# A change to a kernel

A Trainium2 kernel in raw Bass. Each change is traced through the code before it is run; then its result is given, and at the end why.

## The inputs

From the reference program:

~~~python
kernel_name = 'mk_adaln_d1_jaxref_r8_e971c3'
~~~

The reference program's inputs, by name, type and shape:

~~~text
L0_attn_x: float32 [1, 2048, 256]
L0_attn_w_qa: float32 [256, 96]
L0_attn_q_a_norm_w: float32 [96]
L0_attn_w_qb: float32 [96, 3072]
L0_attn_w_kva: float32 [256, 128]
L0_attn_kv_a_norm_w: float32 [64]
L0_attn_w_kvb: float32 [64, 4096]
L0_attn_w_o: float32 [2048, 256]
L0_ffn_w_gate: float32 [256, 8]
L0_ffn_wi_0: float32 [8, 256, 128]
L0_ffn_wi_1: float32 [8, 256, 128]
L0_ffn_wo: float32 [8, 128, 256]
L0_c: float32 [1, 256]
L0_wmod: float32 [256, 1536]
~~~

## The kernel

This version passes the check below. Parts that the changes do not touch are left out, as marked.

~~~python
import math
from contextlib import ExitStack
import numpy as np
import concourse.bass as bass
import concourse.mybir as mybir
F32 = mybir.dt.float32
F32R = mybir.dt.float32r
BF16 = mybir.dt.bfloat16
F16 = mybir.dt.float16
U32 = mybir.dt.uint32
ACT = mybir.ActivationFunctionType
ALU = mybir.AluOpType
AXX = mybir.AxisListType.X
P = 128
S, D = 2048, 256
H, QL, KVL = 16, 96, 64
DN, DR, DV = 128, 64, 128
E, M = 8, 128
NT = S // P
NP = H // 2
KD = D // P
BT = 4
NB = NT // BT
BW = BT * P
SCALE = 1.0 / math.sqrt(DN + DR)
LN_EPS, RMS_EPS = 1e-5, 1e-6
# ... lines 27 to 32 left out
FIRST = []
# ... lines 34 to 37 left out
NC = len(CHUNKS)
FIRST.append(NC)
S_RING, P_RING, PT_RING, MX_RING = 5, 8, 5, 8
# ... lines 41 to 65 left out
    turn, at = divmod(s - FIRST[1], NC)
# ... lines 67 to 81 left out
def adaln_block_kernel(nc, x, w_qa, q_norm, w_qb, w_kva, kv_norm, w_kvb, w_o, w_gate, wi_0, wi_1, wo, c, wmod,
                       cos_t, sin_t, cos_k, sin_k, out):
    stack = ExitStack()
    def sb(scope, name, shape, dt=F32):
        return scope.enter_context(nc.sbuf_tensor(name, shape, dt))
    def sem(name):
        return stack.enter_context(nc.semaphore(name))
    with stack:
        bank = [stack.enter_context(nc.psum_tensor(f"bank{n}", [P, BW], F32)) for n in range(8)]
        lat = sb(stack, "lat", [P, NT, H * KVL])
        w_vo = sb(stack, "w_vo", [P, NP, D])
        rowsum = sb(stack, "rowsum", [P, NT, H + 2, 4])
        ident = sb(stack, "ident", [P, P])
        gates = sb(stack, "gates", [P, 2, D])
        modc = sb(stack, "modc", [P, 4, KD])
        neg_half = sb(stack, "neg_half", [P, 2 * BT])
        turnstile = sb(stack, "turnstile", [P, 1])
# ... lines 99 to 110 left out
        wq_dram = nc.dram_tensor("wq_parts", (2, NP + 1, QL, 3 * P), F32, kind="Internal").ap()
# ... lines 112 to 115 left out
def prepare(nc, sb, sem, k):
    bank, lat, ident, modc, gates, neg_half = k["bank"], k["lat"], k["ident"], k["modc"], k["gates"], k["neg_half"]
    turnstile = k["turnstile"]
    w_vo, wq_dram, values, ident16, mask16 = k["w_vo"], k["wq_dram"], k["values"], k["ident16"], k["mask16"]
    kt = [(k["kt_a_hi"], k["kt_a_lo"]), (k["kt_b_hi"], k["kt_b_lo"]), (k["ql_hi"], k["ql_lo"])]
    with ExitStack() as own:
        flat = lat[:, :, :].rearrange("p t n -> p (t n)")
# ... lines 123 to 130 left out
        xs = sb(own, "xs", [P, NT, D])
# ... lines 132 to 142 left out
        stats = sb(own, "stats", [P, BT, 6])
        mv = sb(own, "mv", [P, BT, 2])
        rstd = sb(own, "rstd", [P, BT])
# ... lines 146 to 151 left out
        xn = xn_place[:, 0:BT * D].rearrange("p (t n) -> p t n", t=BT)
        qn = xn_place[:, BT * D:BT * (D + QL)].rearrange("p (t n) -> p t n", t=BT)
        ht = ht_place.rearrange("p (k n) -> p k n", k=KD)
# ... lines 155 to 178 left out
        for at, hd in ((KVL, 0), (P, 1)):
            moves += [(at, 0, even[:, :, hd], 1.0), (at, 1, odd[:, :, hd], 1.0)]
        for at, hd in ((2 * P, 1), (2 * P + DR, 0)):
# ... lines 182 to 190 left out
        with nc.Block() as block:
# ... lines 192 to 359 left out
            def _(pe):
# ... lines 361 to 388 left out
                for g in range(2):
                    for j in range(8):
                        last = pe.matmul(bank[g][0:QL, j * KVL:j * KVL + KVL], wqb_t[:, 8 * g + j, :], wk_t[:, 8 * g + j, :],
# ... lines 392 to 394 left out
                for n in range(NP // 2):
                    for j in range(4):
                        h = 4 * n + j
                        last = pe.matmul(bank[2 + n][(h % 2) * KVL:(h % 2) * KVL + KVL, (j // 2) * D:(j // 2) * D + D],
# ... lines 399 to 403 left out
                with pe.Fori(0, NB) as b:
                    pe.wait_ge(xn_ok, b * BT + BT)
                    for kd in range(KD):
                        for t in range(BT):
                            last = pe.transpose(bank[kd][:, t * P:t * P + P], xn[:, t, kd * P:kd * P + P], ident[:, :])
                        last.then_inc(xt_mm, 1)
                    pe.wait_ge(ht_ok, b * KD + KD)
                    for t in range(BT):
                        for kd in range(KD):
                            last = pe.matmul(bank[2 + t][:, 0:QL + KVL + DR], ht[:, kd, t * P:t * P + P], wa[:, kd, :],
# ... lines 414 to 416 left out
                    for n, at in enumerate((0, KVL)):
                        for t in range(BT):
                            last = pe.transpose(bank[6 + n][:, t * P:t * P + P], kk[:, t, at:at + P], ident[:, :])
                        last.then_inc(kk_mm, 1)
                    for t in range(BT):
                        last = pe.transpose(bank[0][0:QL, t * P:t * P + P], qn[:, t, :], ident[:, :])
                    last.then_inc(kk_mm, 1)
def attend(nc, sb, sem, k):
    bank, lat, rowsum, ident, wq_dram, values = k["bank"], k["lat"], k["rowsum"], k["ident"], k["wq_dram"], k["values"]
# ... lines 426 to 430 left out
    with ExitStack() as own:
        wq = [sb(own, f"wq_pair_{p}", [QL, 3 * P], F32R) for p in ("hi", "lo")]
# ... lines 433 to 465 left out
        def query_products(pe, g, part, use):
            w = [wq[p][:, part * P:part * P + P] for p in range(2)]
            x = [ql[p][:, g].rearrange("p t n -> p (t n)") for p in range(2)]
            for n, (a, b) in enumerate(((0, 0), (0, 1), (1, 0))):
                last = pe.matmul(bank_of(use)[:, :], w[a], x[b], start=(n == 0), stop=(n == 2))
            last.then_inc(use_done, 1)
        ROT, PLAIN = (slice(DR, P), slice(0, DR)), (slice(0, DR), slice(DR, P))
        def query_cosine(dve, g, part, use):
            at = slice(g * BW, g * BW + BW)
# ... lines 475 to 482 left out
        def query_sum(dve, hd):
            dve.tensor_tensor(out=qf[ROT[hd], hd, :], in0=qf[ROT[hd], hd, :], in1=qs[ROT[hd], :], op=ALU.add).then_inc(q_sum, 1)
        def query_high(act, g, hd, n):
            act.wait_ge(q_sum, n * 2 + (hd + 1))
            act.activation(q_hi[:, g % 2, hd, :], qf[:, hd, :], ACT.Copy).then_inc(q_hi_ok, 1)
        def query_low(pool, g, hd, n):
            pool.wait_ge(q_hi_ok, n * 2 + (hd + 1))
            pool.tensor_tensor(out=q_lo[:, g % 2, hd, :], in0=qf[:, hd, :], in1=q_hi[:, g % 2, hd, :].bitcast(F32),
                               op=ALU.subtract).then_inc(q_lo_ok, 1)
        with nc.Block() as block:
            @block.sync
            def _(sp):
                for part in range(2):
                    sp.dma_start(wq[part][:, :].bitcast(F32), wq_dram[part, 0]).then_inc(wq_in, 16)
                with sp.Fori(0, NP) as hp:
                    sp.wait_ge(use_done, hp * NU + (BASE_USES + USE["q", NG - 2, 2] + 1))
                    for part in range(2):
                        sp.dma_start(wq[part][:, :].bitcast(F32),
                                     wq_dram[part, bass.ds(hp + 1, 1)].rearrange("g p n -> (g p) n")).then_inc(wq_in, 16)
                sp.wait_ge(wq_in, 32 * (NP + 1))
            @block.gpsimd
            def _(pool):
                pool.memset(rowsum[:, :, :, :], 0.0).then_inc(zeroed, 1)
                for hd in range(2):
                    query_low(pool, 0, hd, 0)
                def low_parts(hp, s):
# ... lines 509 to 511 left out
                    pool.tensor_tensor(out=pt_lo[:, s % PT_RING, 0:n], in0=full, in1=cut(full),
                                       op=ALU.subtract).then_inc(low_ok["p"], 1)
# ... lines 514 to 516 left out
                with pool.Fori(0, NP) as hp:
# ... lines 518 to 525 left out
            def _(act):
                act.sem_inc(exp_done, CREDIT)
                act.sem_inc(bank_read["a"], CREDIT)
# ... lines 529 to 534 left out
                def exponentials(hp, s):
# ... lines 536 to 541 left out
                    act.activation(probs[:, s % P_RING, 0:n * P], s_bank[s % S_RING][:, 0:n * P], ACT.Exp,
                                   bias=shift[:, item % MX_RING:item % MX_RING + 1],
                                   accum_out=rowsum[:, i, h, c:c + 1] if hp is None else
                                   rowsum[:, i, bass.ds(hp * 2 + (2 * ahead + h), 1), c]).then_inc(exp_done, 1)
                def evacuate(hp, s):
# ... lines 547 to 549 left out
                    act.activation(pt[:, s % PT_RING, 0:n * P], bank_of(u)[:, 0:n * P], ACT.Copy).then_inc(bank_read["a"], 1)
# ... lines 551 to 563 left out
                with act.Fori(0, NP) as hp:
# ... lines 565 to 576 left out
            def _(dve):
                dve.sem_inc(bank_read["v"], CREDIT)
                dve.sem_inc(sum_read, 1)
# ... lines 580 to 586 left out
                def maximum(hp, item):
                    slot, chunks = item % MX_RING, chunks_of(item)
                    for s in chunks:
# ... lines 590 to 592 left out
                        if len(chunks) > 1:
                            dve.tensor_reduce(out=mx[:, slot, c:c + 1], in_=of, axis=AXX, op=ALU.max).then_inc(chunk_max, 1)
                        else:
                            dve.tensor_reduce(out=nmx[:, slot:slot + 1], in_=of, axis=AXX, op=ALU.max,
                                              negate=True).then_inc(row_max, 1)
                    if len(chunks) > 1:
                        ahead, s = divmod(chunks[-1], NC)
                        dve.wait_ge(chunk_max, count((ahead * len(MANY) + MANY.index(s) + 1), hp, len(MANY)))
                        dve.tensor_reduce(out=nmx[:, slot:slot + 1], in_=mx[:, slot, 0:len(chunks)], axis=AXX, op=ALU.max,
                                          negate=True).then_inc(row_max, 1)
                    dve.wait_ge(row_max, count(item + 1, hp, NI))
                    dve.tensor_scalar(shift[:, slot:slot + 1], nmx[:, slot:slot + 1], P_SHIFT, None, ALU.add).then_inc(max_ok, 1)
                def move(hp, item):
                    for s in chunks_of(item):
# ... lines 607 to 612 left out
                        if low_on_vector(s):
                            wait_read(dve, hp, u)
                            dve.tensor_tensor(out=pt_lo[:, s % PT_RING, 0:n * P], in0=full, in1=cut(full),
                                              op=ALU.subtract).then_inc(low_ok["v"], 1)
# ... lines 617 to 620 left out
                with dve.Fori(0, NP) as hp:
                    for r in ROUNDS:
# ... lines 623 to 631 left out
                        dve.tensor_reduce(out=lat[:, i, bass.ds(hp * (2 * KVL) + h * KVL, KVL)],
                                          in_=o_bank[:, 0:2 * KVL].rearrange("p (a n) -> p n a", a=2), axis=AXX,
                                          op=ALU.add).then_inc(sum_read, 1)
# ... lines 635 to 640 left out
            def _(pe):
                pe.sem_inc(use_done, CREDIT)
                pe.sem_inc(pv_done, CREDIT)
# ... lines 644 to 651 left out
                def scores(hp, item):
# ... lines 653 to 658 left out
                    for s in chunks_of(item):
                        _, c, n = CHUNKS[s % NC]
                        to = s_bank[s % S_RING]
                        cols = max(n * P, 2 * P)
                        at = slice(c * BW, c * BW + cols)
                        keys = [kt_hi[h][:, at], kt_lo[h][:, at]]
                        diagonal = s == chunks_of(item)[-1]
                        pe.wait_ge(exp_done, count(CREDIT + s - S_RING + 1, hp, NC))
                        for m, (a, b) in enumerate(((0, 0), (0, 1), (1, 0))):
                            last = pe.matmul(to[:, 0:cols], q[a], keys[b], start=(m == 0), stop=(m == 2 and not diagonal))
                        if diagonal:
                            last = pe.matmul(to[:, (n - 1) * P:n * P], ident16[:, :], mask16[:, :], start=False, stop=True)
                        last.then_inc(sc_done, 1)
                def transpose(hp, s):
                    u, n = use_of(s), CHUNKS[s % NC][2]
                    pe.wait_ge(exp_done, count(CREDIT + s + 1, hp, NC))
                    if not (hp is None and s < 2):
                        wait_read(pe, hp, u - 2)
                    for j in range(n):
                        last = pe.transpose(bank_of(u)[:, j * P:j * P + P], probs[:, s % P_RING, j * P:j * P + P], ident[:, :])
                    last.then_inc(use_done, 1)
                def weigh(hp, s):
                    item, c, n = CHUNKS[s]
                    e = "v" if low_on_vector(s) else "p"
                    pe.wait_ge(low_ok[e], hp * LOWS[e] + lows(e, s + 1))
                    if s == FIRST[item]:
                        pe.wait_ge(sum_read, hp * NI + (item + 1))
                    for j in range(n):
                        key = 4 * c + j
                        high = cut(pt[:, s % PT_RING, j * P:j * P + P])
                        end = s == FIRST[item + 1] - 1 and j == n - 1
                        pe.matmul(o_bank[:, 0:2 * KVL], high, values[:, key, :], start=(c == 0 and j == 0), stop=False)
                        last = pe.matmul(o_bank[:, 0:KVL], pt_lo[:, s % PT_RING, j * P:j * P + P], values[:, key, 0:KVL],
                                         start=False, stop=end)
                    last.then_inc(pv_done, 1)
# ... lines 694 to 697 left out
                with pe.Fori(0, NP) as hp:
                    for r in ROUNDS:
                        scores(hp, r)
                        new, old = chunks_of(r - 1), chunks_of(r - 2)
                        while new or old:
                            for s in new[:2]:
                                transpose(hp, s)
                            for s in old[:2]:
                                weigh(hp, s)
                            new, old = new[2:], old[2:]
                        for c, part in prep_parts(r):
                            if c == NG - 1 and part == 0:
                                pe.wait_ge(wq_in, hp * 32 + 64)
                            use = USE["q", c, part]
                            wait_read(pe, hp, use - 2)
                            query_products(pe, (c + 1) % NG, part, use)
def cut(a):
# ... lines 715 to 736 stand in the diff
        top = sb(own, "top", [P, BT, 8])
        top_at = sb(own, "top_at", [P, BT, 8], U32)
        top_f = sb(own, "top_f", [P, BT, 2])
        gap = sb(own, "gap", [P, BT])
        ratio = sb(own, "ratio", [P, BT])
# ... lines 742 to 929 stand in the diff
    inv = (np.float32(1.0) / np.float32(10000.0) ** (np.arange(0, DR, 2, dtype=np.float32) / np.float32(DR))).astype(np.float32)
    freqs = np.outer(np.arange(S, dtype=np.float32), inv).astype(np.float32)
    emb = np.concatenate((freqs, freqs), -1)
    return np.cos(emb).astype(np.float32), np.sin(emb).astype(np.float32)
def kernel(**inputs):
    import concourse.bacc as bacc
    from concourse.bass_utils import run_bass_kernel_spmd
    nc = bacc.Bacc("TRN2", target_bir_lowering=False, num_devices=1)
    cos, sin = rotary_tables()
    signs = np.where(np.arange(DR) % 2 == 0, np.float32(-1), np.float32(1))
# ... lines 940 to 944 left out
    out = nc.dram_tensor("out_0", (1, S, D), F32, kind="ExternalOutput").ap()
# ... lines 946 to 948 left out
~~~

## The check

Each version is built for the chip and then run in the instruction-level simulator with its race detector on. The run must end, and the outputs must be finite and agree with the reference within bounds. A version can fail by a data race, a semaphore race, a deadlock, NaN or inf, wrong values, a read of memory that it has not written, or a refusal by the build. The simulator fills memory that was never written with NaN and refuses most reads of bytes that still belong to an earlier tile. The race detector takes semaphore waits and drains, with what follows from them, as order. Queue order serves between TensorE's matmuls and transposes, except in the row-tile case below; on another engine it does not order a compute instruction's write after an earlier compute instruction's read, whatever the distance. It also counts as data races, when nothing orders them, two engines on one PSUM bank and 32-partition quadrant, reads included; two matmuls from different row tiles of one tiling mode into one bank and quadrant; and two Pool instructions in which different Q7 cores both read or both write the same 16 partitions, the cores being counted from each operand's start partition. A wait on an engine's compute instruction covers its earlier compute instructions. Most reads of SBUF or PSUM bytes last written under another tensor's name are refused, padding included.

## Change 1, to the kernel above

~~~diff
--- before.py
+++ after.py
@@ -715,22 +715,35 @@
     return a.bitcast(BF16).rearrange("p (n e) -> p n e", e=2)[:, :, 1]
 def experts(nc, sb, sem, k):
     bank, lat, rowsum, ident, gates = k["bank"], k["lat"], k["rowsum"], k["ident"], k["gates"]
-    modc, neg_half, w_vo, turnstile = k["modc"], k["neg_half"], k["w_vo"], k["turnstile"]
+    modc, neg_half, turnstile = k["modc"], k["neg_half"], k["turnstile"]
+    up_bank = ((bank[0], bank[1]), (bank[6], bank[7]))
+    down_bank, front_bank = bank[2:4], bank[4:6]
     with ExitStack() as own:
         xs = sb(own, "xs_again", [P, NT, D])
-        wi = [sb(own, f"wi_{n}", [P, KD, E, M]) for n in range(2)]
-        wo = sb(own, "wo_sb", [P, E, D])
+        w_vo = k["w_vo"]
+        wvo_hi = sb(own, "wvo_hi", [P, NP, D], F32R)
+        wvo_lo = sb(own, "wvo_lo", [P, NP, D], F32R)
+        wi_hi = [sb(own, f"wi_{n}_hi", [P, KD, E, M], F32R) for n in range(2)]
+        wi_lo = [sb(own, f"wi_{n}_lo", [P, KD, E, M], F32R) for n in range(2)]
+        wo_hi = sb(own, "wo_hi", [P, E, D], F32R)
+        wo_lo = sb(own, "wo_lo", [P, E, D], F32R)
+        wo = w_vo
         wg = sb(own, "wg", [P, KD, E])
-        den = sb(own, "den", [P, BT, H])
-        rden = sb(own, "rden", [P, BT, H])
+        rden = sb(own, "rden", [P, NT, H])
         lat_n = sb(own, "lat_n", [P, 2, H, KVL])
-        lat_t = sb(own, "lat_t", [P, 2, NP, P])
-        y = sb(own, "y", [P, BT, D])
+        lat_hi = sb(own, "lat_hi", [P, NP, P], F32R)
+        lat_lo = sb(own, "lat_lo", [P, NP, P], F32R)
         stats = sb(own, "stats2", [P, BT, 6])
         mv = sb(own, "mv2", [P, BT, 2])
         rstd = sb(own, "rstd2", [P, BT])
         xn = sb(own, "xn2", [P, BT, D])
         ht = sb(own, "ht2", [P, KD, BW])
+        ht_hi = sb(own, "ht2_hi", [P, KD, BW], F32R)
+        ht_lo = sb(own, "ht2_lo", [P, KD, BW], F32R)
+        silu = sb(own, "expert_silu", [P, 2, BW])
+        stage = [xn[:, :, :].rearrange("p t (a m) -> p (t a) m", m=M), ht[:, :, :].rearrange("p k (a m) -> p (k a) m", m=M),
+                 silu[:, :, :].rearrange("p k (a m) -> p (k a) m", m=M)]
+        pieces = [(n, kd) for n in range(2) for kd in range(KD)]
         places = sb(own, "places", [P, E], mybir.dt.int32)
         placesf = sb(own, "placesf", [P, E])
         logits = sb(own, "logits", [P, BT, E])
@@ -742,188 +755,357 @@
         total = sb(own, "total", [P, BT])
         first_w = sb(own, "first_w", [P, BT])
         second_w = sb(own, "second_w", [P, BT])
+        route1 = sb(own, "route1", [P, BT, E])
+        route2 = sb(own, "route2", [P, BT, E])
         route = sb(own, "route", [P, BT, E])
-        route2 = sb(own, "route2", [P, BT, E])
-        silu = sb(own, "silu", [P, 2, BW])
-        inner = sb(own, "inner", [P, 2, BW])
-        names = ("x2_in wi_in wo_in wg_in place_i place_f wo_ok den_ok rden_ok latn_ok latt_mm latt_ok att_mm y_ok st2_ok mv2_ok "
-                 "var2_ok rstd2_ok xn2_ok xt2_mm ht2_ok lg_mm lg_ok top_ok at_ok gap_ok ratio_ok tot_ok w1_ok w2_ok topf_ok "
-                 "route_a route_ok up_mm silu_ok inner_ok down_mm down_read out_ok").split()
-        q = {n: sem(n) for n in names}
+        inner = silu
+        inner_hi = sb(own, "inner_hi", [P, 2, BW], F32R)
+        inner_lo = sb(own, "inner_lo", [P, 2, BW], F32R)
+        dma = {n: sem(n) for n in "x2_in wo_in wg_in out_ok".split()}
+        wi_in = [sem(f"wi_in_{i}") for i in range(len(pieces))]
+        place_i, place_f = sem("place_i"), sem("place_f")
+        whole_ok, w_hi, w_lo = sem("whole_ok"), sem("w_hi"), sem("w_lo")
+        den_ok, rden_ok, latn_ok = sem("den_ok"), sem("rden_ok"), sem("latn_ok")
+        flipped = sem("flipped")
+        lath_ok, latl_ok = sem("lath_ok"), sem("latl_ok")
+        att_mm, y_ok = sem("att_mm"), sem("y_ok")
+        st2_ok, mv2_ok, var2_ok, rstd2_ok, xn2_ok = (sem(n) for n in ("st2_ok", "mv2_ok", "var2_ok", "rstd2_ok", "xn2_ok"))
+        xt2_mm, ht2_ok, hth_ok, htl_ok = sem("xt2_mm"), sem("ht2_ok"), sem("hth_ok"), sem("htl_ok")
+        lg_mm, lg_ok, top_ok, gap_ok, at_ok, topf_ok = (sem(n) for n in ("lg_mm", "lg_ok", "top_ok", "gap_ok", "at_ok", "topf_ok"))
+        ratio_ok, tot_ok, w1_ok, w2_ok = sem("ratio_ok"), sem("tot_ok"), sem("w1_ok"), sem("w2_ok")
+        routes, route_ok = sem("routes"), sem("route_ok")
+        up_mm = sem("up_mm")
+        silu_ok = sem("silu_ok")
+        inner_ok = sem("inner_ok")
+        inh_ok, inl_ok = sem("inh_ok"), sem("inl_ok")
+        down_mm = sem("down_mm")
+        down_read = sem("down_read")
+        PASSES = ((0, 0), (0, 1), (1, 0))
+        front_tile = {e: e for e in range(BT)}
+        NORM_AT, LOGITS_AT = BT + 1, BT + 2
         with nc.Block() as block:
             @block.sync
             def _(sp):
-                sp.dma_start(xs[:, :, :], k["x"].rearrange("a (t p) d -> p (a t) d", p=P)).then_inc(q["x2_in"], 16)
-                sp.dma_start(wg[:, :, :], k["w_gate"].rearrange("(k p) e -> p k e", p=P)).then_inc(q["wg_in"], 16)
-                sp.dma_start(wo[:, :, :], k["wo"].rearrange("e p d -> p e d")).then_inc(q["wo_in"], 16)
-                for n, w in enumerate(("wi_0", "wi_1")):
-                    for kd in range(KD):
-                        sp.dma_start(wi[n][:, kd], k[w].rearrange("e (k p) m -> k p e m", p=P)[kd]).then_inc(q["wi_in"], 16)
+                sp.dma_start(xs[:, :, :], k["x"].rearrange("a (t p) d -> p (a t) d", p=P)).then_inc(dma["x2_in"], 16)
+                for i, (n, kd) in enumerate(pieces):
+                    if i == len(stage):
+                        sp.wait_ge(w_lo, 1)
+                        sp.dma_start(wo[:, :, :], k["wo"].rearrange("e p d -> p e d")).then_inc(dma["wo_in"], 16)
+                    if i >= len(stage):
+                        sp.wait_ge(w_lo, 2 + i - len(stage))
+                    sp.dma_start(stage[i % len(stage)], k[f"wi_{n}"].rearrange("e (k p) m -> k p e m", p=P)[kd]).then_inc(wi_in[i], 16)
+                sp.dma_start(wg[:, :, :], k["w_gate"].rearrange("(k p) e -> p k e", p=P)).then_inc(dma["wg_in"], 16)
                 rows = k["out"].rearrange("a (t p) d -> p (a t) d", p=P)
                 with sp.Fori(0, NB) as b:
-                    sp.wait_ge(q["down_read"], b * (BT * E) + BT * E)
-                    sp.dma_start(rows[:, bass.ds(b * BT, BT), :], y[:, :, :]).then_inc(q["out_ok"], 16)
-                sp.wait_ge(q["out_ok"], 16 * NB)
+                    sp.wait_ge(down_read, b * (BT * E) + (BT + BT * E))
+                    sp.dma_start(rows[:, bass.ds(b * BT, BT), :], xs[:, bass.ds(b * BT, BT), :]).then_inc(dma["out_ok"], 16)
+                sp.wait_ge(dma["out_ok"], 16 * NB)
             @block.gpsimd
             def _(pool):
-                pool.iota(places[:, :], pattern=[[1, E]], base=0, channel_multiplier=0).then_inc(q["place_i"], 1)
-                pool.wait_ge(q["place_i"], 1)
-                pool.tensor_copy(placesf[:, :], places[:, :]).then_inc(q["place_f"], 1)
-                pool.wait_ge(q["wo_in"], 16)
-                for e in range(E):
-                    pool.tensor_tensor(out=wo[:, e, :], in0=wo[:, e, :], in1=gates[:, 1, :], op=ALU.mult).then_inc(q["wo_ok"], 1)
-                with pool.Fori(0, NB) as b:
-                    pool.wait_ge(q["var2_ok"], b + 1)
-                    pool.tensor_tensor(out=rstd[:, :], in0=rstd[:, :], in1=neg_half[:, 0:BT], op=ALU.pow).then_inc(q["rstd2_ok"], 1)
+                pool.iota(places[:, :], pattern=[[1, E]], base=0, channel_multiplier=0).then_inc(place_i, 1)
+                pool.wait_ge(place_i, 1)
+                pool.tensor_copy(placesf[:, :], places[:, :]).then_inc(place_f, 1)
+                pool.wait_ge(rden_ok, 1)
+                with pool.Fori(0, NB) as f:
+                    for t in range(BT):
+                        pool.wait_ge(flipped, f * (2 * BT) + (2 * t + 2))
+                        tile = bass.ds(f * BT + t, 1)
+                        pool.tensor_tensor(out=lat_n[:, t % 2], in0=lat[:, tile, :].rearrange("p a (h n) -> p (a h) n", h=H),
+                                           in1=rden[:, tile, :].rearrange("p a h -> p (a h)").unsqueeze(2).to_broadcast([P, H, KVL]),
+                                           op=ALU.mult).then_inc(latn_ok, 1)
+                    pool.wait_ge(var2_ok, f + 1)
+                    pool.tensor_tensor(out=rstd[:, :], in0=rstd[:, :], in1=neg_half[:, 0:BT], op=ALU.pow).then_inc(rstd2_ok, 1)
             @block.scalar
             def _(act):
-                with act.Fori(0, NB) as b:
-                    for t in range(BT):
-                        for half in range(2):
-                            act.wait_ge(q["latt_mm"], b * 8 + (2 * t + half + 1))
-                            if t >= 2:
-                                act.wait_ge(q["att_mm"], b * BT + (t - 1))
-                            act.activation(lat_t[:, t % 2, 4 * half:4 * half + 4, :],
-                                           bank[half][:, :].rearrange("p (j n) -> p j n", n=P), ACT.Copy).then_inc(q["latt_ok"], 1)
+                def flip_high(f, t, first=False):
+                    if not (first and t == 0):
+                        act.wait_ge(att_mm, f * BT + t)
+                    for half in range(2):
+                        act.wait_ge(flipped, f * (2 * BT) + (4 + 2 * t + half + 1))
+                        act.activation(lat_hi[:, 4 * half:4 * half + 4, :].rearrange("p j n -> p (j n)"),
+                                       front_bank[half][:, :], ACT.Copy).then_inc(lath_ok, 1)
+                def normed(f):
                     for kd in range(KD):
-                        act.wait_ge(q["xt2_mm"], b * KD + (kd + 1))
-                        act.activation(ht[:, kd, :], bank[4 + kd][:, :], ACT.Identity, scale=modc[:, 3, kd:kd + 1],
-                                       bias=modc[:, 2, kd:kd + 1]).then_inc(q["ht2_ok"], 1)
-                    act.wait_ge(q["gap_ok"], b + 1)
-                    act.activation(ratio[:, :], gap[:, :], ACT.Exp).then_inc(q["ratio_ok"], 1)
+                        act.wait_ge(xt2_mm, f * KD + (kd + 1))
+                        act.activation(ht[:, kd, :], front_bank[kd][:, :], ACT.Identity, scale=modc[:, 3, kd:kd + 1],
+                                       bias=modc[:, 2, kd:kd + 1]).then_inc(ht2_ok, 1)
+                def normed_high(f):
+                    act.wait_ge(ht2_ok, f * KD + KD)
+                    for kd in range(KD):
+                        act.activation(ht_hi[:, kd, :], ht[:, kd, :], ACT.Copy).then_inc(hth_ok, 1)
+                def weight_ratio(f):
+                    act.wait_ge(gap_ok, f + 1)
+                    act.activation(ratio[:, :], gap[:, :], ACT.Exp).then_inc(ratio_ok, 1)
+                def expert_silu(b, e):
+                    act.wait_ge(up_mm, b * E + (e + 1))
+                    act.wait_ge(inl_ok, b * E + (e + 1))
+                    act.activation(silu[:, e % 2, :], up_bank[e % 2][0][:, :], ACT.Silu).then_inc(silu_ok, 1)
+                def expert_high(b, e):
+                    act.wait_ge(inner_ok, b * E + (2 + e + 1))
+                    act.wait_ge(down_mm, b * (BT * E) + BT * (e + 1))
+                    act.activation(inner_hi[:, e % 2, :], inner[:, e % 2, :], ACT.Copy).then_inc(inh_ok, 1)
+                def turn(b, last):
+                    f = b + 1
                     for e in range(E):
-                        act.wait_ge(q["up_mm"], b * E + (e + 1))
-                        if e >= 2:
-                            act.wait_ge(q["inner_ok"], b * E + (e - 1))
-                        act.activation(silu[:, e % 2, :], bank[(0, 6)[e % 2]][:, :], ACT.Silu).then_inc(q["silu_ok"], 1)
+                        if e in front_tile and not last:
+                            flip_high(f, front_tile[e])
+                        if e < E - 1:
+                            expert_silu(b, e + 1)
+                            if e == LOGITS_AT and not last:
+                                normed_high(f)
+                            expert_high(b, e + 1)
+                        elif not last:
+                            expert_silu(f, 0)
+                            expert_high(f, 0)
+                            weight_ratio(f)
+                        if e == NORM_AT and not last:
+                            normed(f)
+                act.activation(wvo_hi[:, :, :], w_vo[:, :, :], ACT.Copy).then_inc(w_hi, 1)
+                flip_high(0, 0, True)
+                for i, (n, kd) in enumerate(pieces):
+                    act.wait_ge(wi_in[i], 16)
+                    act.activation(wi_hi[n][:, kd], stage[i % len(stage)], ACT.Copy).then_inc(w_hi, 1)
+                    if i == 1:
+                        flip_high(0, 1, True)
+                flip_high(0, 2, True)
+                act.wait_ge(whole_ok, 1)
+                act.activation(wo_hi[:, :, :], wo[:, :, :], ACT.Copy).then_inc(w_hi, 1)
+                flip_high(0, 3, True)
+                normed(0)
+                normed_high(0)
+                weight_ratio(0)
+                expert_silu(0, 0)
+                expert_high(0, 0)
+                with act.Fori(0, NB - 1) as b:
+                    turn(b, False)
+                turn(NB - 1, True)
             @block.vector
             def _(dve):
-                dve.wait_ge(q["x2_in"], 16)
-                dve.wait_ge(q["place_f"], 1)
-                with dve.Fori(0, NB) as b:
-                    dve.tensor_reduce(out=den[:, :, :], in_=rowsum[:, bass.ds(b * BT, BT), 0:H, :], axis=AXX,
-                                      op=ALU.add).then_inc(q["den_ok"], 1)
-                    dve.wait_ge(q["den_ok"], b + 1)
-                    dve.reciprocal(rden[:, :, :], den[:, :, :]).then_inc(q["rden_ok"], 1)
-                    dve.wait_ge(q["rden_ok"], b + 1)
-                    for t in range(BT):
-                        if t >= 2:
-                            dve.wait_ge(q["latt_mm"], b * 8 + (2 * t - 2))
-                        dve.tensor_tensor(out=lat_n[:, t % 2], in0=lat[:, bass.ds(b * BT + t, 1), :].rearrange(
-                            "p a (h n) -> p (a h) n", h=H), in1=rden[:, t, :].unsqueeze(2).to_broadcast([P, H, KVL]),
-                            op=ALU.mult).then_inc(q["latn_ok"], 1)
-                    with_x = xs[:, bass.ds(b * BT, BT), :]
-                    for t in range(BT):
-                        dve.wait_ge(q["att_mm"], b * BT + (t + 1))
-                        dve.tensor_tensor(out=y[:, t, :], in0=bank[2 + t % 2][:, 0:D], in1=with_x[:, t, :],
-                                          op=ALU.add).then_inc(q["y_ok"], 1)
-                    for t in range(BT):
-                        dve.wait_ge(q["y_ok"], b * BT + (t + 1))
-                        dve.bn_stats(stats[:, t, :], y[:, t, :]).then_inc(q["st2_ok"], 1)
-                    dve.wait_ge(q["st2_ok"], b * BT + BT)
+                def flip_low(f, t, first=False):
+                    if not (first and t == 0):
+                        dve.wait_ge(att_mm, f * BT + t)
+                    for half in range(2):
+                        dve.wait_ge(lath_ok, f * (2 * BT) + (2 * t + half + 1))
+                        hi = lat_hi[:, 4 * half:4 * half + 4, :].rearrange("p j n -> p (j n)")
+                        dve.tensor_tensor(out=lat_lo[:, 4 * half:4 * half + 4, :].rearrange("p j n -> p (j n)"),
+                                          in0=front_bank[half][:, :], in1=hi.bitcast(F32), op=ALU.subtract).then_inc(latl_ok, 1)
+                def add_attention(f, t):
+                    tile = xs[:, bass.ds(f * BT + t, 1), :].rearrange("p a d -> p (a d)")
+                    dve.wait_ge(att_mm, f * BT + (t + 1))
+                    dve.tensor_tensor(out=tile, in0=front_bank[0][:, 0:D], in1=tile, op=ALU.add).then_inc(y_ok, 1)
+                    dve.wait_ge(y_ok, f * BT + (t + 1))
                     dve.memset(turnstile[:, :], 0.0)
-                    for t in range(BT):
-                        dve.bn_aggr(mv[:, t, :], stats[:, t, :]).then_inc(q["mv2_ok"], 1)
-                    dve.wait_ge(q["mv2_ok"], b * BT + BT)
-                    dve.tensor_scalar(rstd[:, :], mv[:, :, 1], LN_EPS, None, ALU.add).then_inc(q["var2_ok"], 1)
-                    dve.wait_ge(q["rstd2_ok"], b + 1)
-                    for t in range(BT):
-                        dve.tensor_scalar(xn[:, t, :], y[:, t, :], mv[:, t, 0:1], rstd[:, t:t + 1], ALU.subtract,
-                                          ALU.mult).then_inc(q["xn2_ok"], 1)
-                    dve.wait_ge(q["lg_mm"], b + 1)
-                    dve.tensor_copy(logits[:, :, :], bank[3][:, 0:BT * E].rearrange("p (t e) -> p t e", e=E)).then_inc(q["lg_ok"], 1)
-                    dve.wait_ge(q["lg_ok"], b + 1)
+                    dve.bn_stats(stats[:, t, :], tile).then_inc(st2_ok, 1)
+                def normalise(f):
+                    dve.wait_ge(st2_ok, f * BT + BT)
                     dve.memset(turnstile[:, :], 0.0)
                     for t in range(BT):
-                        dve.max(top[:, t, :], logits[:, t, :]).then_inc(q["top_ok"], 1)
-                    dve.wait_ge(q["top_ok"], b * BT + BT)
-                    dve.tensor_tensor(out=gap[:, :], in0=top[:, :, 1], in1=top[:, :, 0], op=ALU.subtract).then_inc(q["gap_ok"], 1)
-                    for t in range(BT):
-                        dve.max_index(top_at[:, t, :], top[:, t, :], logits[:, t, :]).then_inc(q["at_ok"], 1)
-                    dve.wait_ge(q["at_ok"], b * BT + BT)
-                    dve.tensor_copy(top_f[:, :, :], top_at[:, :, 0:2]).then_inc(q["topf_ok"], 1)
-                    dve.wait_ge(q["ratio_ok"], b + 1)
-                    dve.tensor_scalar(total[:, :], ratio[:, :], 1.0, None, ALU.add).then_inc(q["tot_ok"], 1)
-                    dve.wait_ge(q["tot_ok"], b + 1)
-                    dve.reciprocal(first_w[:, :], total[:, :]).then_inc(q["w1_ok"], 1)
-                    dve.wait_ge(q["w1_ok"], b + 1)
-                    dve.tensor_tensor(out=second_w[:, :], in0=ratio[:, :], in1=first_w[:, :], op=ALU.mult).then_inc(q["w2_ok"], 1)
-                    dve.wait_ge(q["topf_ok"], b + 1)
-                    dve.wait_ge(q["w2_ok"], b + 1)
-                    for t in range(BT):
-                        for n, (to, w) in enumerate(((route, first_w), (route2, second_w))):
+                        dve.bn_aggr(mv[:, t, :], stats[:, t, :]).then_inc(mv2_ok, 1)
+                    dve.wait_ge(mv2_ok, f * BT + BT)
+                    dve.tensor_scalar(rstd[:, :], mv[:, :, 1], LN_EPS, None, ALU.add).then_inc(var2_ok, 1)
+                    dve.wait_ge(rstd2_ok, f + 1)
+                    for t in range(BT):
+                        tile = xs[:, bass.ds(f * BT + t, 1), :].rearrange("p a d -> p (a d)")
+                        dve.tensor_scalar(xn[:, t, :], tile, mv[:, t, 0:1], rstd[:, t:t + 1], ALU.subtract,
+                                          ALU.mult).then_inc(xn2_ok, 1)
+                def normed_low(f):
+                    for kd in range(KD):
+                        dve.wait_ge(hth_ok, f * KD + (kd + 1))
+                        dve.tensor_tensor(out=ht_lo[:, kd, :], in0=ht[:, kd, :], in1=ht_hi[:, kd, :].bitcast(F32),
+                                          op=ALU.subtract).then_inc(htl_ok, 1)
+                def choose(f):
+                    dve.wait_ge(lg_mm, f + 1)
+                    dve.tensor_copy(logits[:, :, :], front_bank[0][:, 0:BT * E].rearrange("p (t e) -> p t e", e=E)).then_inc(lg_ok, 1)
+                    dve.wait_ge(lg_ok, f + 1)
+                    dve.memset(turnstile[:, :], 0.0)
+                    for t in range(BT):
+                        dve.max(top[:, t, :], logits[:, t, :]).then_inc(top_ok, 1)
+                    dve.wait_ge(top_ok, f * BT + BT)
+                    dve.tensor_tensor(out=gap[:, :], in0=top[:, :, 1], in1=top[:, :, 0], op=ALU.subtract).then_inc(gap_ok, 1)
+                    for t in range(BT):
+                        dve.max_index(top_at[:, t, :], top[:, t, :], logits[:, t, :]).then_inc(at_ok, 1)
+                    dve.wait_ge(at_ok, f * BT + BT)
+                    dve.tensor_copy(top_f[:, :, :], top_at[:, :, 0:2]).then_inc(topf_ok, 1)
+                def weigh(f):
+                    dve.wait_ge(ratio_ok, f + 1)
+                    dve.tensor_scalar(total[:, :], ratio[:, :], 1.0, None, ALU.add).then_inc(tot_ok, 1)
+                    dve.wait_ge(tot_ok, f + 1)
+                    dve.reciprocal(first_w[:, :], total[:, :]).then_inc(w1_ok, 1)
+                    dve.wait_ge(w1_ok, f + 1)
+                    dve.tensor_tensor(out=second_w[:, :], in0=ratio[:, :], in1=first_w[:, :], op=ALU.mult).then_inc(w2_ok, 1)
+                    dve.wait_ge(topf_ok, f + 1)
+                    dve.wait_ge(w2_ok, f + 1)
+                    for t in range(BT):
+                        for n, (to, w) in enumerate(((route1, first_w), (route2, second_w))):
                             dve.tensor_scalar(to[:, t, :], placesf[:, :], top_f[:, t, n:n + 1], w[:, t:t + 1], ALU.is_equal,
-                                              ALU.mult).then_inc(q["route_a"], 1)
-                    dve.wait_ge(q["route_a"], b * (2 * BT) + 2 * BT)
-                    dve.tensor_tensor(out=route[:, :, :], in0=route[:, :, :], in1=route2[:, :, :], op=ALU.add).then_inc(q["route_ok"], 1)
-                    dve.wait_ge(q["route_ok"], b + 1)
+                                              ALU.mult).then_inc(routes, 1)
+                    dve.wait_ge(routes, f * (2 * BT) + 2 * BT)
+                    dve.tensor_tensor(out=route[:, :, :], in0=route1[:, :, :], in1=route2[:, :, :], op=ALU.add).then_inc(route_ok, 1)
+                def expert_inner(b, e):
+                    dve.wait_ge(silu_ok, b * E + (e + 1))
+                    dve.tensor_tensor(out=inner[:, e % 2, :], in0=silu[:, e % 2, :], in1=up_bank[e % 2][1][:, :],
+                                      op=ALU.mult).then_inc(inner_ok, 1)
+                def expert_low(b, e):
+                    dve.wait_ge(inh_ok, b * E + (e + 1))
+                    dve.tensor_tensor(out=inner_lo[:, e % 2, :], in0=inner[:, e % 2, :], in1=inner_hi[:, e % 2, :].bitcast(F32),
+                                      op=ALU.subtract).then_inc(inl_ok, 1)
+                def expert_add(b, e):
+                    for t in range(BT):
+                        tile = xs[:, bass.ds(b * BT + t, 1), :].rearrange("p a d -> p (a d)")
+                        dve.wait_ge(down_mm, b * (BT * E) + (2 * BT + BT * e + t // 2 * 2 + 2))
+                        dve.scalar_tensor_tensor(out=tile, in0=down_bank[t // 2][:, (t % 2) * D:(t % 2) * D + D],
+                                                 scalar=route[:, t, e:e + 1], in1=tile, op0=ALU.mult,
+                                                 op1=ALU.add).then_inc(down_read, 1)
+                def turn(b, last):
+                    f = b + 1
+                    dve.wait_ge(route_ok, f)
                     for e in range(E):
-                        dve.wait_ge(q["silu_ok"], b * E + (e + 1))
-                        dve.tensor_tensor(out=inner[:, e % 2, :], in0=silu[:, e % 2, :], in1=bank[(1, 7)[e % 2]][:, :],
-                                          op=ALU.mult).then_inc(q["inner_ok"], 1)
-                        for t in range(BT):
-                            dve.wait_ge(q["down_mm"], b * (BT * E) + (BT * e + t + 1))
-                            dve.scalar_tensor_tensor(out=y[:, t, :], in0=bank[2 + t][:, 0:D], scalar=route[:, t, e:e + 1],
-                                                     in1=y[:, t, :], op0=ALU.mult, op1=ALU.add).then_inc(q["down_read"], 1)
-                    dve.wait_ge(q["out_ok"], b * 16 + 16)
+                        if e in front_tile and not last:
+                            flip_low(f, front_tile[e])
+                        if e < E - 1:
+                            expert_inner(b, e + 1)
+                            if e == LOGITS_AT and not last:
+                                normed_low(f)
+                            expert_low(b, e + 1)
+                        elif not last:
+                            expert_inner(f, 0)
+                            expert_low(f, 0)
+                        if e in front_tile and not last:
+                            add_attention(f, front_tile[e])
+                        expert_add(b, e)
+                        if e == NORM_AT - 1 and not last:
+                            normalise(f)
+                        if e == LOGITS_AT and not last:
+                            choose(f)
+                    if not last:
+                        weigh(f)
+                dve.sem_inc(inner_ok, 2)
+                dve.sem_inc(inl_ok, 2)
+                dve.sem_inc(down_read, BT)
+                dve.tensor_reduce(out=rden[:, :, :], in_=rowsum[:, :, 0:H, :], axis=AXX, op=ALU.add).then_inc(den_ok, 1)
+                dve.wait_ge(den_ok, 1)
+                dve.reciprocal(rden[:, :, :], rden[:, :, :]).then_inc(rden_ok, 1)
+                dve.wait_ge(w_hi, 1)
+                dve.tensor_tensor(out=wvo_lo[:, :, :], in0=w_vo[:, :, :], in1=wvo_hi[:, :, :].bitcast(F32),
+                                  op=ALU.subtract).then_inc(w_lo, 1)
+                flip_low(0, 0, True)
+                dve.wait_ge(dma["wo_in"], 16)
+                dve.tensor_tensor(out=wo[:, :, :], in0=wo[:, :, :],
+                                  in1=gates[:, 1:2, :].to_broadcast([P, E, D]), op=ALU.mult).then_inc(whole_ok, 1)
+                dve.wait_ge(dma["x2_in"], 16)
+                add_attention(0, 0)
+                for n in range(2):
+                    flip_low(0, n + 1, True)
+                    for kd in range(KD):
+                        i = pieces.index((n, kd))
+                        dve.wait_ge(w_hi, 2 + i)
+                        dve.tensor_tensor(out=wi_lo[n][:, kd], in0=stage[i % len(stage)], in1=wi_hi[n][:, kd].bitcast(F32),
+                                          op=ALU.subtract).then_inc(w_lo, 1)
+                    add_attention(0, n + 1)
+                dve.wait_ge(w_hi, 6)
+                dve.tensor_tensor(out=wo_lo[:, :, :], in0=wo[:, :, :], in1=wo_hi[:, :, :].bitcast(F32),
+                                  op=ALU.subtract).then_inc(w_lo, 1)
+                flip_low(0, 3, True)
+                add_attention(0, 3)
+                normalise(0)
+                normed_low(0)
+                dve.wait_ge(place_f, 1)
+                choose(0)
+                expert_inner(0, 0)
+                expert_low(0, 0)
+                weigh(0)
+                with dve.Fori(0, NB - 1) as b:
+                    turn(b, False)
+                turn(NB - 1, True)
             @block.tensor
             def _(pe):
-                pe.wait_ge(q["wg_in"], 16)
-                pe.wait_ge(q["wi_in"], 16 * 2 * KD)
-                pe.wait_ge(q["wo_ok"], E)
-                with pe.Fori(0, NB) as b:
-                    def flip(t):
-                        pe.wait_ge(q["latn_ok"], b * BT + (t + 1))
-                        flat = lat_n[:, t % 2].rearrange("p h n -> p (h n)")
-                        for half in range(2):
-                            if t >= 1:
-                                pe.wait_ge(q["latt_ok"], b * 8 + (2 * t - 1 + half))
-                            for j in range(4):
-                                at = (4 * half + j) * P
-                                last = pe.transpose(bank[half][:, j * P:j * P + P], flat[:, at:at + P], ident[:, :])
-                            last.then_inc(q["latt_mm"], 1)
-                    def project(t):
-                        pe.wait_ge(q["latt_ok"], b * 8 + (2 * t + 2))
-                        if t >= 2:
-                            pe.wait_ge(q["y_ok"], b * BT + (t - 1))
-                        for g in range(NP):
-                            last = pe.matmul(bank[2 + t % 2][:, 0:D], lat_t[:, t % 2, g, :], w_vo[:, g, :], start=(g == 0),
-                                             stop=(g == NP - 1))
-                        last.then_inc(q["att_mm"], 1)
-                    for t in range(BT):
-                        flip(t)
-                        project(t)
-                    pe.wait_ge(q["xn2_ok"], b * BT + BT)
+                def flip(f, t):
+                    pe.wait_ge(latn_ok, f * BT + (t + 1))
+                    if t > 0:
+                        pe.wait_ge(y_ok, f * BT + t)
+                    flat = lat_n[:, t % 2].rearrange("p h n -> p (h n)")
+                    for half in range(2):
+                        for j in range(4):
+                            at = (4 * half + j) * P
+                            last = pe.transpose(front_bank[half][:, j * P:j * P + P], flat[:, at:at + P], ident[:, :])
+                        last.then_inc(flipped, 1)
+                def project(f, t):
+                    pe.wait_ge(lath_ok, f * (2 * BT) + (2 * t + 2))
+                    pe.wait_ge(latl_ok, f * (2 * BT) + (2 * t + 2))
+                    for g in range(NP):
+                        for a, w in PASSES:
+                            last = pe.matmul(front_bank[0][:, 0:D], (lat_hi, lat_lo)[a][:, g, :], (wvo_hi, wvo_lo)[w][:, g, :],
+                                             start=(g == 0 and a == w), stop=(g == NP - 1 and a == 1))
+                    last.then_inc(att_mm, 1)
+                def flip_normed(f):
+                    pe.wait_ge(xn2_ok, f * BT + BT)
                     for kd in range(KD):
                         for t in range(BT):
-                            last = pe.transpose(bank[4 + kd][:, t * P:t * P + P], xn[:, t, kd * P:kd * P + P], ident[:, :])
-                        last.then_inc(q["xt2_mm"], 1)
-                    pe.wait_ge(q["ht2_ok"], b * KD + KD)
+                            last = pe.transpose(front_bank[kd][:, t * P:t * P + P], xn[:, t, kd * P:kd * P + P], ident[:, :])
+                        last.then_inc(xt2_mm, 1)
+                def gate(f):
+                    pe.wait_ge(ht2_ok, f * KD + KD)
                     for t in range(BT):
                         for kd in range(KD):
-                            last = pe.matmul(bank[3][:, t * E:t * E + E], ht[:, kd, t * P:t * P + P], wg[:, kd, :],
+                            last = pe.matmul(front_bank[0][:, t * E:t * E + E], ht[:, kd, t * P:t * P + P], wg[:, kd, :],
                                              start=(kd == 0), stop=(kd == KD - 1))
-                    last.then_inc(q["lg_mm"], 1)
-                    def up(e):
-                        if e >= 2:
-                            pe.wait_ge(q["inner_ok"], b * E + (e - 1))
-                        for n in range(2):
-                            for kd in range(KD):
-                                last = pe.matmul(bank[((0, 6)[e % 2], (1, 7)[e % 2])[n]][:, :], wi[n][:, kd, e, :], ht[:, kd, :],
-                                                 start=(kd == 0), stop=(kd == KD - 1))
-                        last.then_inc(q["up_mm"], 1)
-                    up(0)
+                    last.then_inc(lg_mm, 1)
+                def up(b, e):
+                    if e == 0:
+                        pe.wait_ge(hth_ok, b * KD + KD)
+                        pe.wait_ge(htl_ok, b * KD + KD)
+                    pe.wait_ge(inner_ok, b * E + (e + 1))
+                    for n in range(2):
+                        for kd in range(KD):
+                            for w, x in PASSES:
+                                last = pe.matmul(up_bank[e % 2][n][:, :], (wi_hi, wi_lo)[w][n][:, kd, e, :],
+                                                 (ht_hi, ht_lo)[x][:, kd, :], start=(kd == 0 and w == x),
+                                                 stop=(kd == KD - 1 and w == 1))
+                    last.then_inc(up_mm, 1)
+                def down(b, e):
+                    pe.wait_ge(inh_ok, b * E + (e + 1))
+                    pe.wait_ge(inl_ok, b * E + (2 + e + 1))
+                    for t in range(BT):
+                        if t % 2 == 0:
+                            pe.wait_ge(down_read, b * (BT * E) + (BT * e + t + 2))
+                        to = down_bank[t // 2][:, (t % 2) * D:(t % 2) * D + D]
+                        for a, w in PASSES:
+                            last = pe.matmul(to, (inner_hi, inner_lo)[a][:, e % 2, t * P:t * P + P], (wo_hi, wo_lo)[w][:, e, :],
+                                             start=(a == w), stop=(a == 1))
+                        last.then_inc(down_mm, 1)
+                def turn(b, last):
+                    f = b + 1
                     for e in range(E):
-                        if e + 1 < E:
-                            up(e + 1)
-                        pe.wait_ge(q["inner_ok"], b * E + (e + 1))
-                        for t in range(BT):
-                            if e >= 1:
-                                pe.wait_ge(q["down_read"], b * (BT * E) + (BT * (e - 1) + t + 1))
-                            else:
-                                pe.wait_ge(q["lg_ok"], b + 1)
-                            pe.matmul(bank[2 + t][:, 0:D], inner[:, e % 2, t * P:t * P + P], wo[:, e, :], start=True,
-                                      stop=True).then_inc(q["down_mm"], 1)
+                        if e in front_tile and not last:
+                            if front_tile[e] == 0:
+                                pe.wait_ge(lg_ok, f)
+                            flip(f, front_tile[e])
+                        if e < E - 1:
+                            up(b, e + 1)
+                        elif not last:
+                            up(f, 0)
+                        if e in front_tile and not last:
+                            project(f, front_tile[e])
+                        if e == NORM_AT and not last:
+                            flip_normed(f)
+                        if e == LOGITS_AT and not last:
+                            gate(f)
+                        down(b, e)
+                pe.sem_inc(flipped, 4)
+                pe.sem_inc(down_mm, 2 * BT)
+                for t in range(BT):
+                    flip(0, t)
+                    if t == 0:
+                        pe.wait_ge(w_lo, 1)
+                    project(0, t)
+                flip_normed(0)
+                pe.wait_ge(dma["wg_in"], 16)
+                gate(0)
+                pe.wait_ge(w_lo, 2 + 2 * KD)
+                up(0, 0)
+                with pe.Fori(0, NB - 1) as b:
+                    turn(b, False)
+                turn(NB - 1, True)
 NAMES = ["L0_attn_x", "L0_attn_w_qa", "L0_attn_q_a_norm_w", "L0_attn_w_qb", "L0_attn_w_kva", "L0_attn_kv_a_norm_w",
          "L0_attn_w_kvb", "L0_attn_w_o", "L0_ffn_w_gate", "L0_ffn_wi_0", "L0_ffn_wi_1", "L0_ffn_wo", "L0_c", "L0_wmod"]
 def rotary_tables():
~~~

### Trace

1. The diff, all inside `experts`:
- Banks: `up_bank` (0,1) and (6,7), `down_bank` 2 and 3, `front_bank` 4 and 5.
- Buffers: new F32R hi/lo tensors; `wo = w_vo`; `rden` covers NT tiles; `y` removed, results kept in `xs`; `stage` aliases `xn`, `ht`, `silu`; `inner = silu`.
- Semaphores: one per name, `wi_in` one per piece; credits `inner_ok` 2, `inl_ok` 2, `down_read` 4, `flipped` 4, `down_mm` 8.
- SP stages four `wi` pieces; Pool takes over `lat_n`; ACT, DVE and PE are rewritten as a prologue, `Fori(0, NB - 1)` and a last turn. `front_tile` is e = 0..3, `NORM_AT` 5, `LOGITS_AT` 6.

2. SBUF per partition, in KiB. New: xs 16, wvo 16, wi 32, wo 16, rden 1, lat_n 8, lat hi/lo 8, xn 4, ht 12, silu 4, inner hi/lo 8, small about 1: 126. Old: 16+16+8+8+8+4+4+4+4+4 plus small, about 77. Printed persistent tensors: lat 64, w_vo 8, rowsum 4.5, gates 2, ident 0.5: 79, total about 205. Lines 99 to 110 are left out, so the total cannot be formed; the aliasing of `wo`, `stage` and `inner` indicates a budget that was counted.

3. Staging. Pieces 0..2 go to `xn`, `ht`, `silu` at once, each 8×128. At i = 3, SP waits `w_lo>=1` (after `wvo_lo`, itself after `w_hi>=1`) before overwriting `w_vo`, then `w_lo>=2` (`wi_lo` piece 0) before refilling `xn`. ACT's `w_hi` order is wvo 1, pieces 2..5, wo 6; DVE waits `2 + i` and 6, which match. All reads are under the name the DMA wrote.

4. Does DVE's `wo *= gates` overwrite `w_vo` safely? `wo_in>=16` follows the DMA, which followed `w_lo>=1`. `wo_hi` waits `whole_ok`; `wo_lo` waits `w_hi>=6`. Ordered.

5. Stage reuse. `normalise(0)` writes `xn`, read by `wi_lo` piece 3 on DVE: `wait_ge(st2_ok, 4)` is on a later DVE instruction and covers it; `w_hi>=6` covers ACT's read. `normed(0)` writes `ht` after `xt2_mm`, which follows `xn2_ok>=4`, later than `wi_lo` piece 1. `expert_silu(0,0)` waits `up_mm>=1`, and PE waited `w_lo>=6` before `up(0,0)`. All three close.

6. Prologue deadlock? Pool: `flipped>=2` and `>=4` pass on credit; t=2 needs 6, flip 0. PE flip(0,0), ACT flip_high(0,0) at `flipped>=5,6`, DVE flip_low, project, `att_mm`=1. DVE waits `wo_in`, issued after `w_lo>=1`. add_attention(0,0), flip(0,1). ACT does pieces 0,1 then flip_high(0,1); DVE flip_low(0,1), wi_lo 0,1 (w_lo 2,3), which frees piece 3's DMA. ACT pieces 2,3, flip_high(0,2). DVE flip_low(0,2), `w_hi>=4,5`. No cycle.

7. `lat_n` slot reuse: Pool tile g waits `flipped>=2g+2`, real count 2g−2, flips through tile g−2, the last reader of that slot. Correct; for f=1, t=0 it needs 10, tile 2's flip.

8. Front banks. flip_low waits `lath_ok` per half, so ACT and DVE never share a bank. project waits both `lath_ok` and `latl_ok` at 2t+2. flip(t>0) waits `y_ok`; bank 5's readers were covered by project. flip_normed waits `xn2_ok`, after add_attention(3). gate waits `ht2_ok>=2`. flip(f,0) waits `lg_ok>=f`. `lat_hi`/`lat_lo` writes wait `att_mm>=f*4+t`. Closed.

9. `ht`, `ht_hi`, `ht_lo`. normed_high(f) at e=6 stands after expert_silu(b,7), which waits `up_mm>=b*8+8`, the last reader of `ht_hi`; DVE's earlier read in normed_low(b) is covered since up(b,0) waited `htl_ok`. normed_low(f) follows through `hth_ok`. normed(f) writes `ht` after `xt2_mm`, later on PE than gate(b) and up(b,0). `xn` rewrite in normalise(f) follows `att_mm`, later than flip_normed(b).

10. Expert slots, global n = 8b+e. expert_silu waits `inl_ok>=n+1`, real n−1: expert_low(n−2). up waits `inner_ok>=n+1`: inner(n−2), itself after silu(n−2). expert_high waits `inner_ok>=n+3`, inner(n), and `down_mm>=4n+4`, real 4(n−1): down(n−2). DVE's read of `inner_hi` by low(n−2) is covered by silu(n)'s wait. expert_low(n) inherits down(n−2) via `inh_ok`. down waits `inh_ok>=n+1`, `inl_ok>=n+3`. Counts agree.

11. Down banks. down t=0 waits `down_read>=4n+2`, real 4n−2: adds t=0,1 of expert n−1; t=2 waits all four. expert_add t=0,1 waits `down_mm>=8+4n+2`, both halves of bank 2; t=2,3 waits 4n+4. Two groups share a bank in sequence; the second start clears only bits of a finished group, which the Trainium skill page "PSUM — Partial Sum Buffer" states leaves the data. With PASSES, `a == w` holds only for (0,0) and `a == 1` only for the last.

12. Same-engine read after write on `xs` in expert_add: add(n,t) reads what add(n−1,t) wrote. The wait on `down_mm` covers down(n) t=0,1, which waited `down_read` for adds t=0,1 of n−1; likewise t=2,3. For e=0, add_attention was covered by `y_ok`, and normalise's reads by `route_ok>=f`, a later DVE instruction.

13. `route` and small tiles. weigh(f) writes `route` after `routes` wait on DVE instructions later than expert_add(b,7). `route1/2` rewrite: route add of b is covered by `route_ok`. `total`, `first_w`, `second_w` are covered the same way. `ratio` write: `gap_ok>=f+1` is later than weigh(b). `gap` write: weigh(b) waited `ratio_ok`. `logits`, `top`, `top_at`, `top_f`: readers covered by `at_ok`, `topf_ok`, `route_ok`. `stats` rewrite follows `y_ok`; `mv`, `rstd` follow `st2_ok`, and Pool's pow is covered by `rstd2_ok`.

14. Loop deadlock? At e: PE flip, up(e+1), project, down(e). ACT flip_high, silu(e+1), high(e+1) needing down(e−1), done. DVE flip_low, inner, low, add_attention, add(e). At e=4 normalise needs Pool's pow after t=3's `lat_n`, available. e=5: PE flip_normed before down(5); ACT normed after high(6), needing only down(4). e=6: gate needs `ht2_ok`; DVE normed_low after inner(7), ACT normed_high before high(7): same order. e=7: up(f,0) needs `htl_ok`, given at e=6. ACT weight_ratio needs choose at e=6. Pool for f+1, t=0,1 runs early into free slots. Nothing cycles.

15. Output: `down_read>=b*32+36`, real 32(b+1); last b=3 needs 132 = 4+128. `xs` tiles of block b are not written afterwards.

16. Semaphores with credits: each credit comes from the engine that increments it, issued first, as `attend` does; `wait_ge(att_mm, f*BT+t)` at 0 is skipped. Increments are single-engine throughout; `wi_in` is per piece. Operands: DVE takes one PSUM input at most, Pool none; F32R writes come from ACT and DVE, not from DMA. 49 semaphores are within 256 on the core, of which some are reserved.

17. No race, cycle or unwritten read is found. The riskiest new access is the in-place `xs` update in expert_add, closed by `pe.wait_ge(down_read, ... + t + 2)` through `down_mm`. The remaining risk is SBUF space with unseen tensors. The forecast is a pass.

Verdict before the run: it passes the check (chance of passing: 70 in 100).

### Result

The version passed the check.

## Why change 1 passed

A near version failed with a data race:

~~~text
PsumBankConflict: PSUM bank conflict (core 0): DVE READ(bank2) and the earlier PE WRITE(bank2) both use PSUM bank 2, partitions 0-31, and nothing orders them: the earlier instruction is PE instruction #9458 and engine DVE is only synchronized with PE instructions through #9455.
Prior Instruction I-6788 :  PE Matmult out=[dt.float32@bank2_set+256:[[512, 128], [1, 256]]] in=[dt.float32r@wo_hi_set:[[2048, 128], [1, 256]], dt.float32r@inner_lo_set+128:[[1024, 128], [1, 128]]] start_tensor_calc=False stop_tensor_calc=True tile_size=(128, 128) tile_position=(0, 0)  update:S[down_mm]++1
[cut]
~~~

From that version to this one:

~~~diff
--- before.py
+++ after.py
@@ -953,5 +953,5 @@
                     for t in range(BT):
                         tile = xs[:, bass.ds(b * BT + t, 1), :].rearrange("p a d -> p (a d)")
-                        dve.wait_ge(down_mm, b * (BT * E) + (2 * BT + BT * e + t + 1))
+                        dve.wait_ge(down_mm, b * (BT * E) + (2 * BT + BT * e + t // 2 * 2 + 2))
                         dve.scalar_tensor_tensor(out=tile, in0=down_bank[t // 2][:, (t % 2) * D:(t % 2) * D + D],
                                                  scalar=route[:, t, e:e + 1], in1=tile, op0=ALU.mult,
~~~

The tightest place is the pair of down banks. `down` puts two tiles in one bank, `down_bank[t // 2][:, (t % 2) * D:(t % 2) * D + D]`, and raises `down_mm` once per tile. The rule comes from the check and from the Trainium skill page "PSUM — Partial Sum Buffer": two engines must not use one bank and quadrant unordered, even on disjoint columns.

With n = 8b+e and a credit of 8, the wait `2 * BT + BT * e + t // 2 * 2 + 2` asks for 8+4n+2 at t = 0 and 1, and 8+4n+4 at t = 2 and 3. Both tiles of a bank are finished before DVE reads either. In the other direction, `pe.wait_ge(down_read, b * (BT * E) + (BT * e + t + 2))` holds PE until both reads of expert n−1 in that bank are done.

The near version waited for `t + 1`, so at t = 0 it covered only the first tile. Its message fits: the write is `bank2_set+256`, the t = 1 columns, with `inner_lo_set+128` and `wo_hi_set`, the last pass, which updates `down_mm`. DVE was synchronized through #9455 and the write is #9458, three later, which matches the three `PASSES` of tile 1. Neither version's behaviour on the chip was run.

The trace in hindsight. Step 11 decided it: it counted the `expert_add` wait as 8+4n+2, both halves of bank 2, the line the near version lacked. Step 17 ranked the `xs` update riskiest instead, though its closing chain runs through the same two waits. One value in step 11 is false: "t=2,3 waits 4n+4" omits the credit; the wait is 8+4n+4, and 4n+4 is the real count. Step 2 rested on left-out lines and guessed that the budget "was counted". Step 16's "within 256" ignored the semaphores of `prepare` and `attend`, mostly left out. The pass settles both doubts for the build: SBUF space and semaphores suffice.

To carry over. When a change packs two matmul outputs into one PSUM bank and quadrant, check that the reader of the first is ordered against every matmul into that bank and quadrant, not only the one for its own columns, and that the next write there is ordered after every read.
